# A change to a kernel

A Trainium2 kernel in raw Bass. Each change is traced through the code before it is run; then its result is given, and at the end why.

## The inputs

From the reference program:

~~~python
kernel_name = 'mk_audio_tower_d1_tok_audfeat512_r4_8d91f5'
~~~

The reference program's inputs, by name, type and shape:

~~~text
x: float32 [64, 196, 96]
L0_tok_kv_w: float32 [1152, 96]
L0_tok_kv_g: float32 [1152]
L0_tok_kv_b: float32 [1152]
L0_tok_kv_m: float32 [1152]
L0_tok_kv_v: float32 [1152]
L0_tok_q_w: float32 [384, 96]
L0_tok_q_g: float32 [384]
L0_tok_q_b: float32 [384]
L0_tok_q_m: float32 [384]
L0_tok_q_v: float32 [384]
L0_tok_proj_w: float32 [128, 768]
L0_tok_proj_g: float32 [128]
L0_tok_proj_b: float32 [128]
L0_tok_proj_m: float32 [128]
L0_tok_proj_v: float32 [128]
L0_tok_attention_biases: float32 [12, 196]
L0_tok_bias_idxs: int32 [49, 196]
L0_attn_W_Q: float32 [128, 128]
L0_attn_W_K: float32 [128, 128]
L0_attn_W_V: float32 [128, 128]
L0_attn_W_G: float32 [128, 128]
L0_attn_W_O: float32 [128, 128]
L0_attn_gn_weight: float32 [128]
L0_attn_gn_bias: float32 [128]
L0_ffn_gate_w: float32 [128, 16]
L0_ffn_w1: float32 [16, 128, 512]
L0_ffn_b1: float32 [16, 512]
L0_ffn_w2: float32 [16, 512, 128]
L0_ffn_b2: float32 [16, 128]
L0_ffn_sw1: float32 [128, 512]
L0_ffn_sb1: float32 [512]
L0_ffn_sw2: float32 [512, 128]
L0_ffn_sb2: float32 [128]
~~~

## The kernel

This version passes the check below. Parts that the changes do not touch are left out, as marked.

~~~python
import math
from contextlib import ExitStack
import numpy as np
import concourse.bass as bass
from concourse import mybir
F32 = mybir.dt.float32
BF16 = mybir.dt.bfloat16
I32 = mybir.dt.int32
ALU = mybir.AluOpType
ACT = mybir.ActivationFunctionType
AX = mybir.AxisListType
ds = bass.ds
B, RES, STRIDE = 64, 14, 2
N = RES * RES
NQ = (RES // STRIDE) ** 2
C = 96
CA = C + 1
H, KD, VD = 12, 32, 64
DH = H * VD
NOFF = N
HALF = N // 2
ROWS = H * NQ
CH = 5
CR = -(-ROWS // CH)
D = 128
T2 = 2 * NQ
NP = B // 2
T = B * NQ
EPS = 1e-5
RH, RD = 8, 16
TG = 4
NG = NP // TG
GT = TG * T2
E = 16
HID = 512
HC = HID // 128
CAP = T // E
TH = CAP // 2
EC = 8
ROW = D + E
SA, SB_ = -(-CAP // 16), 16
SLOTS = SA * SB_
RING = 4
EG = 8
def chunk_rows(c):
    return min(CR, ROWS - c * CR)
def build(nc, d, out):
    with ExitStack() as ctx:
        tok_scope = ExitStack()
        scope = [ctx]
        def sb(name, shape, dt=F32):
            return scope[0].enter_context(nc.sbuf_tensor(name, shape, dt))
        def sem(name):
            return ctx.enter_context(nc.semaphore(name))
        psum = ctx.enter_context(nc.psum_tensor("psum", [128, 8, 512], F32))
        bank = [psum[:, k, :] for k in range(8)]
        s_bank, t_bank, m_bank = bank[0:3], bank[3:5], bank[5:8]
        prob_rows = nc.dram_tensor("prob_rows", [T, ROW], F32).ap()
        list_d = nc.dram_tensor("list_scratch", [E, SLOTS], F32).ap()
        bias_d = nc.dram_tensor("bias_scratch", [3, H, NQ * N], F32).ap()
# ... lines 61 to 70 left out
        before = sb("before", [128, 128])
        iota_slot = sb("iota_slot", [T2, SB_])
        tok_col = sb("tok_col", [T2, 1])
        tile_num = sb("tile_num", [T2, TG, EC])
        diag = sb("diag", [EG * SA, EG, SB_])
        h_all = sb("h_all", [T2, NP, D])
        scope[0] = tok_scope
        iota_off = sb("iota_off", [HALF, 2])
        bias_cols = sb("bias_cols", [HALF, 2, H])
        q_w = sb("q_w", [KD, H, C])
        k_w = sb("k_w", [KD, H, C])
        par_qk = sb("par_qk", [KD, 4, 2 * H])
        s_qk = sb("s_qk", [KD, 2, 2 * H])
# ... lines 84 to 86 left out
        NV = (DH + D) // 128
# ... lines 88 to 102 left out
        bias_neg = sb("bias_neg", [CR, CH, N])
        bias_low = sb("bias_low", [CR, 2, CH, N])
# ... lines 105 to 118 left out
        scope[0] = ctx
        hn_t = sb("hn_t", [D, T])
        hn_g = [sb(f"hn_g{p}", [D, GT]) for p in range(2)]
        rows = sb("rows", [T2, NP, ROW])
        logit = sb("logit", [T2, NP, E])
        lmax, lsum = sb("lmax", [T2, NP]), sb("lsum", [T2, NP])
        stats = sb("stats", [T2, TG, 6])
        mean_var = sb("mean_var", [T2, TG, 2])
        rstd = sb("rstd", [T2, TG])
        ln = sb("ln", [T2, TG, D])
        stats2 = sb("stats2", [T2, TG, 6])
        mean_var2 = sb("mean_var2", [T2, TG, 2])
        mean_all, rstd_all = sb("mean_all", [T2, NP]), sb("rstd_all", [T2, NP])
        hn = [sb(f"hn{p}", [T2, TG, D]) for p in range(2)]
        ret_scope = ExitStack()
        scope[0] = ret_scope
        ln_t = sb("ln_t", [D, GT])
        k_t = sb("k_t", [D, GT])
# ... lines 137 to 178 left out
        b2 = [sb(f"b2{p}", [TH, D]) for p in range(RING)]
        ehid = [sb(f"ehid{p}", [128, HC, CAP]) for p in range(2)]
        y = [[sb(f"y{p}{s}", [TH, D]) for s in range(2)] for p in range(RING)]
        small_in, wts2_in = sem("small_in"), sem("wts2_in")
        names = ("step ln_step gn_step stat_step var_ready std_ready ln_ready lt_ready lt_copied q_ready k_ready k_copied vg_ready vg_copied qm_made "
                 "sa_ready sb_ready sb_copied sa_done sb_done pv_ready ret_copied c_ready sq_ready gvar_ready gstd_ready gn_ready "
                 "pool_step z_done zs_ready zt_ready zt_copied wo_ready h2_done stats_done sb2_added l_var l_std hn_ready hnt_ready hnt_copied hng_copied "
                 "rows_copied lg_ready lg_done lx_ready le_ready pr_ready xp_ready xp_copied sh_ready sh_gelu shy_ready shy_taken out_ready "
                 "cnt_ready tot_ready col_ready off_ready slot_ready slot_taken hot_ready made_a made_b slots_split place_ready tile_even tile_odd list_ready list_done lr_ready lr_done "
                 "table_out list_out list_in idx_copied tt_ready tt_copied eh_ready eh_gelu ey_ready ey_taken y_done "
                 "scattered").split()
        (step, ln_step, gn_step, stat_step, var_ready, std_ready, ln_ready, lt_ready, lt_copied, q_ready, k_ready, k_copied, vg_ready, vg_copied, qm_made,
         sa_ready, sb_ready, sb_copied, sa_done, sb_done, pv_ready, ret_copied, c_ready, sq_ready, gvar_ready, gstd_ready, gn_ready,
         pool_step, z_done, zs_ready, zt_ready, zt_copied, wo_ready, h2_done, stats_done, sb2_added, l_var, l_std, hn_ready, hnt_ready, hnt_copied, hng_copied,
         rows_copied, lg_ready, lg_done, lx_ready, le_ready, pr_ready, xp_ready, xp_copied, sh_ready, sh_gelu, shy_ready, shy_taken, out_ready,
         cnt_ready, tot_ready, col_ready, off_ready, slot_ready, slot_taken, hot_ready, made_a, made_b, slots_split, place_ready, tile_even, tile_odd, list_ready, list_done, lr_ready, lr_done,
         table_out, list_out, list_in, idx_copied, tt_ready, tt_copied, eh_ready, eh_gelu, ey_ready, ey_taken, y_done,
         scattered) = (sem(n) for n in names)
        out_sent = [sem(f"out_sent{p}") for p in range(2)]
        tok_in = [sem(f"tok_in{p}") for p in range(RING)]
# ... lines 199 to 202 left out
        bias_back = sem("bias_back")
# ... lines 204 to 209 left out
        bank_read, parts_done = sem("bank_read"), sem("parts_done")
# ... lines 211 to 223 left out
        h_ready, h_copied = sem("h_ready"), sem("h_copied")
        dve_waited, pool_waited = sem("dve_waited"), sem("pool_waited")
        idx_flat = d["idx"].rearrange("q k -> (q k)")
        W7 = 7 * N
        def row_of_h(g):
            return h_all[:, g, :]
        with nc.Block() as block:
# ... lines 231 to 242 left out
                def load_x(i, p):
                    sp.dma_start(x_t[p][0:C, :], d["x_t"][:, ds(i * 2 * N, 2 * N)]).then_inc(x_in[p], 16)
                    sp.dma_start(x_n[p][:, :, 0:C],
                                 d["x"][ds(i * 2, 2)].rearrange("b (s p) c -> p (b s) c", s=2)).then_inc(x_in[p], 16)
# ... lines 247 to 261 left out
                             (before, "before"), (iota_slot, "iota_slot"), (tok_col, "tok_col"), (tile_num, "tile_num"), (diag, "diag")):
# ... lines 263 to 273 left out
                def load_expert(e, p):
                    sp.dma_start(w1[p][:], d["w1"][ds(e, 1)].rearrange("e d h -> (e d) h")).then_inc(ew_in[p], 16)
                    sp.dma_start(w2[p][:], d["w2"][ds(e, 1)].rearrange("e k c n -> (e k) c n")).then_inc(ew_in[p], 16)
                    sp.dma_start(b1[p][:], d["b1"][ds(e, 1)].rearrange("e k c -> (e k) c")).then_inc(ew_in[p], 16)
                    sp.dma_start(b2[p][:], d["b2"][ds(e, 1)].rearrange("e n -> (e n)").partition_broadcast(TH)).then_inc(ew_in[p], 16)
# ... lines 279 to 295 left out
            def _(pool):
# ... lines 297 to 306 left out
                def decay_b(g, u, first=False):
                    k = TG * g + u
                    pool.wait_ge(sb_copied, k + 1)
                    if not (first and u < 2):
                        pool.wait_ge(pv_ready, k - 1)
                    nc.gpsimd.tensor_tensor(sc[u % 2][:, RH // 2:RH, :], sc_tmp[:], decay[:, RH // 2:RH, :], ALU.mult).then_inc(sb_done, 1)
                def squares(g):
                    pool.wait_ge(c_ready, g + 1)
                    nc.gpsimd.tensor_tensor(ret_sq[:], ret_c[:], ret_c[:], ALU.mult).then_inc(sq_ready, 1)
                def gate_input(g):
                    pool.wait_ge(gn_ready, g + 1)
                    nc.gpsimd.tensor_tensor(ret_n[:], ret_n[:], gn_w[:].unsqueeze(1).to_broadcast([T2, TG, D]), ALU.mult).then_inc(pool_step, 1)
                    pool.wait_ge(pool_step, 2 * g + 1)
                    nc.gpsimd.tensor_tensor(ret_n[:], ret_n[:], gn_b[:].unsqueeze(1).to_broadcast([T2, TG, D]), ALU.add).then_inc(pool_step, 1)
                    pool.wait_ge(pool_step, 2 * g + 2)
                    zg = gate_all[:, ds(TG * g, TG), :]
                    nc.gpsimd.tensor_tensor(zg, ret_n[:], zg, ALU.add).then_inc(z_done, 1)
                for u in range(TG):
                    decay_b(0, u, first=True)
# ... lines 326 to 330 left out
                    decay_b(g, 3)
                    gate_input(g - 1)
                squares(NG - 1)
                gate_input(NG - 1)
                with pool.Fori(0, NG // 2) as j:
                    for p in range(2):
                        pool.wait_ge(hn_ready, 2 * j + p + 1)
                        nc.gpsimd.tensor_copy(rows[:, ds(TG * (2 * j + p), TG), 0:D], hn[p][:]).then_inc(rows_copied, 1)
                nc.gpsimd.tensor_tensor(h_all[:], h_all[:], sb2[:].unsqueeze(1).to_broadcast([T2, NP, D]), ALU.add).then_inc(sb2_added, 1)
                def add_residual(g, p):
                    pool.wait_ge(shy_taken, g + 1)
                    nc.gpsimd.tensor_tensor(out_g[p][:], out_g[p][:], h_all[:, ds(TG * g, TG), :], ALU.add).then_inc(out_ready, 1)
                pool.wait_ge(sb2_added, 1)
                with pool.Fori(0, NG // 2) as j:
                    for p in range(2):
                        add_residual(2 * j + p, p)
                for j in range(1, TG, 2):
                    pool.wait_ge(made_a, j + 1)
                    nc.gpsimd.tensor_tensor(hot_at[:, j].rearrange("p c e a -> p c (e a)"), hot_a[:, j].rearrange("p c e a -> p c (e a)"),
                                            tile_num[:, j, :].unsqueeze(2).to_broadcast([T2, EC, E * SA]), ALU.mult).then_inc(tile_odd, 1)
                def gather(p):
                    for s in range(2):
                        nc.gpsimd.indirect_dma_start(out=tok[p][s][:], out_offset=None, in_=prob_rows,
                                                     in_offset=bass.IndirectOffsetOnAxis(ap=idx_from[p][:, s:s + 1], axis=0)).then_inc(tok_in[p], 16)
                pool.wait_ge(table_out, 16)
                pool.wait_ge(idx_copied, RING)
                for e in range(RING - 1):
                    gather(e)
                for p in range(2):
                    pool.wait_ge(out_sent[p], 16 * NG // 2)
                def before_scattered(e):
                    if not (isinstance(e, int) and e == 0):
                        pool.wait_ge(scattered, 32 * e)
                def scatter(e, p):
                    pool.wait_ge(y_done, 2 * e + 2)
                    pool.sem_inc(pool_waited, 1)
                    for s in range(2):
                        nc.gpsimd.indirect_dma_start(out=out, out_offset=bass.IndirectOffsetOnAxis(ap=idx_to[p][:, s:s + 1], axis=0),
                                                     in_=y[p][s][:], in_offset=None, compute_op=ALU.add).then_inc(scattered, 16)
                def step_expert(e, p):
                    gather((p - 1) % RING)
                    before_scattered(e)
                    scatter(e, p)
# ... lines 374 to 383 left out
            def _(act):
# ... lines 385 to 396 left out
                def exps(k, kp):
                    for c in range(CH):
                        m = chunk_rows(c)
                        act.wait_ge(ttr_done, CH * k + c + 1)
                        nc.scalar.activation(probs[0:m, kp, c, :], probs[0:m, kp, c, :], ACT.Exp,
                                             bias=neg_max[0:m, kp, c:c + 1], scale=-1.0).then_inc(exp_done, 1)
                def copy_px(k, b, banks):
                    for a in range(2):
                        act.wait_ge(px_ready, 2 * k + a + 1)
                        nc.scalar.copy(px_t[:, a * 6:(a + 1) * 6, b * NQ:(b + 1) * NQ],
                                       m_bank[banks[a]][0:CA, 0:6 * NQ].rearrange("p (h q) -> p h q", h=6)).then_inc(px_copied, 1)
                def copy_at(i):
                    for a in range(2):
                        act.wait_ge(at_ready, 2 * i + a + 1)
                        nc.scalar.copy(a_t[:, 3 * a:3 * a + 3, :],
                                       m_bank[1 + a][:, 0:3 * T2].rearrange("p (c t) -> p c t", c=3)).then_inc(at_copied, 1)
                def relu(i):
                    act.wait_ge(o_read, 2 * i + 2)
                    nc.scalar.activation(o_u[:], o_sb[:], ACT.Relu, bias=three[:, 0:1]).then_inc(u_ready, 1)
                def body(i, first=False, last=False):
                    exps(2 * i + 1, 1)
                    if not first:
                        relu(i - 1)
                    copy_px(2 * i, 0, (0, 1))
                    if not last:
                        exps(2 * i + 2, 0)
                    copy_px(2 * i + 1, 1, (0, 2))
                    if not first:
                        copy_at(i - 1)
                exps(0, 0)
                body(0, first=True)
                with act.Fori(1, NP - 1) as i:
                    body(i)
                body(NP - 1, last=True)
                relu(NP - 1)
                copy_at(NP - 1)
                act.wait_ge(h_copied, NP)
                def root_ln(n):
                    act.wait_ge(var_ready, n + 1)
                    nc.scalar.activation(rstd[:], rstd[:], ACT.Sqrt).then_inc(std_ready, 1)
                def scores_b(g, u, first=False):
                    k = TG * g + u
                    act.wait_ge(sb_ready, k + 1)
                    if not (first and u < 1):
                        act.wait_ge(sb_done, k)
                    nc.scalar.copy(sc_tmp[:], bank[6][0:T2, 0:GT].rearrange("p (h t) -> p h t", h=TG)).then_inc(sb_copied, 1)
                def copy_lt(g):
                    act.wait_ge(lt_ready, g + 1)
                    nc.scalar.copy(ln_t[:], bank[0][:, 0:GT]).then_inc(lt_copied, 1)
                def copy_k(g):
                    act.wait_ge(k_ready, g + 1)
                    nc.scalar.copy(k_t[:], bank[2][:, 0:GT]).then_inc(k_copied, 1)
                def copy_vg(g):
                    for a in range(2):
                        act.wait_ge(vg_ready, 2 * g + a + 1)
                        vg = bank[3 + a][0:T2, :].rearrange("p (u v) -> p u v", u=2)
                        nc.scalar.copy(v_sb[:, 2 * a:2 * a + 2, :], vg[:, :, 0:D])
                        nc.scalar.copy(gate_all[:, ds(TG * g + 2 * a, 2), :], vg[:, :, D:2 * D]).then_inc(vg_copied, 1)
                def copy_ret(g, first=False):
                    act.wait_ge(pv_ready, TG * g + TG)
                    if not first:
                        act.wait_ge(c_ready, g)
                    nc.scalar.copy(ret[:], bank[7][0:T2, :].rearrange("p (h r) -> p h r", r=RD)).then_inc(ret_copied, 1)
                def root_gn(g):
                    act.wait_ge(gvar_ready, g + 1)
                    nc.scalar.activation(gstd[:], gstd[:], ACT.Sqrt).then_inc(gstd_ready, 1)
                def retention(g, first=False, last=False):
                    scores_b(g, 0, first)
                    scores_b(g, 1)
                    scores_b(g, 2)
                    if not last:
                        root_ln(g + 1)
                    scores_b(g, 3)
                    if not last:
                        copy_lt(g + 1)
                    if not first:
                        root_gn(g - 1)
                    copy_ret(g, first)
                    if not last:
                        copy_k(g + 1)
                        copy_vg(g + 1)
                root_ln(0)
                copy_lt(0)
                copy_k(0)
                copy_vg(0)
                retention(0, first=True)
                with act.Fori(1, NG - 1) as g:
                    retention(g)
                retention(NG - 1, last=True)
                root_gn(NG - 1)
                def silu(g, p):
                    act.wait_ge(z_done, g + 1)
                    nc.scalar.activation(z[p][:], gate_all[:, ds(TG * g, TG), :], ACT.Silu).then_inc(zs_ready, 1)
                def copy_zt(g, p, first=False):
                    act.wait_ge(zt_ready, g + 1)
                    if not first:
                        act.wait_ge(wo_ready, g - 1)
                    nc.scalar.copy(z_t[p][:], bank[0][:, 0:GT]).then_inc(zt_copied, 1)
                silu(0, 0)
                silu(1, 1)
                for g in range(2):
                    copy_zt(g, g, first=True)
                    silu(g + 2, g)
                with act.Fori(1, NG // 2 - 1) as j:
                    for p in range(2):
                        copy_zt(2 * j + p, p)
                        silu(2 * j + p + 2, p)
                copy_zt(NG - 2, 0)
                copy_zt(NG - 1, 1)
                act.wait_ge(l_var, 1)
                nc.scalar.activation(rstd_all[:], rstd_all[:], ACT.Sqrt).then_inc(l_std, 1)
                def copy_hnt(g, p, first=False):
                    act.wait_ge(hnt_ready, g + 1)
                    if not first:
                        act.wait_ge(lg_ready, g - 1)
                    nc.scalar.copy(hn_g[p][:], bank[2 * p][:, 0:GT]).then_inc(hng_copied, 1)
                    nc.scalar.copy(hn_t[:, ds(GT * g, GT)], bank[2 * p][:, 0:GT]).then_inc(hnt_copied, 1)
                def take_logits(g, p):
                    act.wait_ge(lg_ready, g + 1)
                    nc.scalar.copy(logit[:, ds(TG * g, TG), :], bank[1 + 2 * p][0:T2, 0:TG * E].rearrange("p (u e) -> p u e", u=TG)).then_inc(lg_done, 1)
                copy_hnt(0, 0, True)
                copy_hnt(1, 1, True)
# ... lines 519 to 526 left out
                def gelu_shared(g, p, first=False):
                    for c in range(HC):
                        act.wait_ge(sh_ready, HC * g + c + 1)
                        if c == 0 and not first:
                            act.wait_ge(shy_ready, g - 1)
                        nc.scalar.activation(hid[p][:, c, :], bank[c][:, 0:GT], ACT.Gelu_apprx_tanh, bias=sb1[:, c:c + 1]).then_inc(sh_gelu, 1)
                def take_shared(g, p, first=False):
                    act.wait_ge(shy_ready, g + 1)
                    if not first:
                        act.wait_ge(out_sent[p], 16 * ((g - p) // 2) if isinstance(g, int) else 8 * (g - p))
                    nc.scalar.copy(out_g[p][:], bank[5 + 2 * p][0:T2, :].rearrange("p (u c) -> p u c", u=TG)).then_inc(shy_taken, 1)
# ... lines 538 to 551 left out
                def copy_tt(e, p):
                    act.wait_ge(tt_ready, e + 1)
                    nc.scalar.copy(tok_t[p][:], bank[0][:, 0:CAP]).then_inc(tt_copied, 1)
                def gelu_expert(e, p):
                    for c in range(HC):
                        act.wait_ge(eh_ready, 2 * e + c // 2 + 1)
                        nc.scalar.activation(ehid[p % 2][:, c, :], bank[1 + c // 2][:, (c % 2) * CAP:(c % 2 + 1) * CAP], ACT.Gelu_apprx_tanh,
                                             bias=b1[p][:, c:c + 1]).then_inc(eh_gelu, 1)
# ... lines 560 to 569 left out
            def _(dve):
                done = [0]
                def setup(ins):
                    done[0] += 1
                    ins.then_inc(set_dve, 1)
                    return done[0]
# ... lines 576 to 641 left out
                def add_bias(k, kp, first=False, chunks=range(CH)):
                    if not first and 0 in chunks:
                        dve.wait_ge(t_ready, 3 * k - 3)
                    for c in chunks:
                        m = chunk_rows(c)
                        if c % 2 == 0:
                            dve.wait_ge(s_ready, 3 * k + c // 2 + 1)
                            dve.sem_inc(dve_waited, 1)
                        ins = nc.vector.tensor_tensor_reduce(
                            out=probs[0:m, kp, c, :], in0=s_bank[c // 2][0:m, (c % 2) * N:(c % 2 + 1) * N],
                            in1=bias_neg[0:m, c, :], scale=1.0, scalar=3.0e38, op0=ALU.add, op1=ALU.min,
                            accum_out=neg_max[0:m, kp, c:c + 1])
                        ins.then_inc(ttr_done, 1)
                def copy_pt(k, kk, t):
                    if True:
                        w = chunk_cols(t)
                        dve.wait_ge(t_ready, 3 * k + t + 1)
                        nc.vector.tensor_copy(p_t[:, :, 2 * CR * t:2 * CR * t + w],
                                              t_bank[(3 * kk + t) % 2][0:HALF, 0:4 * CR].rearrange("p (s r) -> p s r", s=2)[:, :, 0:w]).then_inc(pt_copied, 1)
                def copy_g(i, g):
                    if True:
                        dve.wait_ge(g_ready, 3 * i + g + 1)
                        nc.vector.tensor_copy(g_t[:, :, 4 * g * NQ:4 * (g + 1) * NQ].rearrange("p b (h q) -> p h b q", h=4),
                                              m_bank[g][0:CA, 0:4 * T2].rearrange("p (h b q) -> p h b q", h=4, b=2)).then_inc(g_copied, 1)
                def take_o(i, first=False):
                    for a in range(2):
                        o = m_bank[a][0:T2, 0:6 * (VD + 1)].rearrange("p (h e) -> p h e", h=6)
                        dve.wait_ge(o_ready, 2 * i + a + 1)
                        nc.vector.reciprocal(o_rec[:, a, :], o[:, :, VD]).then_inc(o_rec_done, 1)
                        dve.wait_ge(o_rec_done, 2 * i + a + 1)
                        if a == 0 and not first:
                            dve.wait_ge(a_ready, i)
                        nc.vector.tensor_tensor(o_sb[:, a * 6 * VD:(a + 1) * 6 * VD].rearrange("p (h e) -> p h e", h=6),
                                                o[:, :, 0:VD], o_rec[:, a, :].unsqueeze(2).to_broadcast([T2, 6, VD]), ALU.mult).then_inc(o_read, 1)
                def take_h(i):
                    dve.wait_ge(h_ready, i + 1)
                    nc.vector.tensor_tensor(row_of_h(i), m_bank[2][0:T2, 0:D], proj_shift[:], ALU.add).then_inc(h_copied, 1)
                def hard_swish(i, first=False):
                    dve.wait_ge(u_ready, i + 1)
                    if not first:
                        dve.wait_ge(at_ready, 2 * i)
                    nc.vector.scalar_tensor_tensor(out=o_a[:], in0=o_u[:], scalar=6.0, in1=o_sb[:], op0=ALU.min, op1=ALU.mult).then_inc(a_ready, 1)
                def body(i, first=False, second=False, last=False):
                    add_bias(2 * i + 1, 1, first=first)
                    copy_pt(2 * i, 0, 0)
                    copy_pt(2 * i, 0, 1)
                    if not last:
                        copy_g(i + 1, 0)
                        copy_g(i + 1, 1)
                    copy_pt(2 * i, 0, 2)
                    if not last:
                        copy_g(i + 1, 2)
                    for t in range(2):
                        copy_pt(2 * i + 1, 1, t)
                    if not last:
                        add_bias(2 * i + 2, 0, chunks=range(0, 2))
                    copy_pt(2 * i + 1, 1, 2)
                    if not last:
                        add_bias(2 * i + 2, 0, chunks=range(2, CH))
                    if not first:
                        hard_swish(i - 1, first=second)
                    take_o(i, first=first)
                    if not first:
                        take_h(i - 1)
                for g in range(3):
                    copy_g(0, g)
                dve.wait_ge(bias_back, 96)
                for part in range(2):
                    nc.vector.tensor_tensor(bias_neg[:, 0:CH - 1], bias_neg[:, 0:CH - 1], bias_low[:, part, 0:CH - 1], ALU.add).then_inc(parts_done, 1)
                    m = chunk_rows(CH - 1)
                    nc.vector.tensor_tensor(bias_neg[0:m, CH - 1], bias_neg[0:m, CH - 1], bias_low[0:m, part, CH - 1], ALU.add).then_inc(parts_done, 1)
                    dve.wait_ge(parts_done, 6 + 2 * (part + 1))
                add_bias(0, 0, first=True)
                body(0, first=True)
                body(1, second=True)
                with dve.Fori(2, NP - 1) as i:
                    body(i)
                body(NP - 1, last=True)
                hard_swish(NP - 1)
                take_h(NP - 1)
                dve.wait_ge(wts2_in, WTS2)
                LN1 = 2 * TG + 1
                GN1 = 4
                def moments(g):
                    for u in range(TG):
                        nc.vector.bn_stats(stats[:, u, :], h_all[:, ds(TG * g + u, 1), :].rearrange("p a c -> p (a c)")).then_inc(ln_step, 1)
                    dve.wait_ge(ln_step, LN1 * g + TG)
                    dve.sem_inc(dve_waited, 1)
                    for u in range(TG):
                        nc.vector.bn_aggr(mean_var[:, u, :], stats[:, u, :]).then_inc(ln_step, 1)
                    dve.wait_ge(ln_step, LN1 * g + 2 * TG)
                    nc.vector.tensor_scalar_add(rstd[:], mean_var[:, :, 1], EPS).then_inc(var_ready, 1)
                def normalise(g, first=False):
                    dve.wait_ge(std_ready, g + 1)
                    nc.vector.reciprocal(rstd[:], rstd[:]).then_inc(ln_step, 1)
                    dve.wait_ge(ln_step, LN1 * g + LN1)
                    if not first:
                        dve.wait_ge(lt_ready, g)
                    for u in range(TG):
                        ins = nc.vector.tensor_scalar(ln[:, u, :], h_all[:, ds(TG * g + u, 1), :].rearrange("p a c -> p (a c)"),
                                                      mean_var[:, u, 0:1], rstd[:, u:u + 1], ALU.subtract, ALU.mult)
                    ins.then_inc(ln_ready, 1)
                def group_norm_a(g):
                    dve.wait_ge(ret_copied, g + 1)
                    nc.vector.tensor_reduce(gmean[:], ret[:], AX.X, ALU.add).then_inc(gn_step, 1)
                    dve.wait_ge(gn_step, GN1 * g + 1)
                    nc.vector.tensor_scalar(gmean[:], gmean[:], 1.0 / RD, None, ALU.mult).then_inc(gn_step, 1)
                    dve.wait_ge(gn_step, GN1 * g + 2)
                    nc.vector.tensor_tensor(ret_c[:], ret[:], gmean[:].unsqueeze(2).to_broadcast([T2, TG * RH, RD]), ALU.subtract).then_inc(c_ready, 1)
                def group_norm_b(g):
                    dve.wait_ge(sq_ready, g + 1)
                    nc.vector.tensor_reduce(gstd[:], ret_sq[:], AX.X, ALU.add).then_inc(gn_step, 1)
                    dve.wait_ge(gn_step, GN1 * g + 3)
                    nc.vector.tensor_scalar(gstd[:], gstd[:], 1.0 / RD, EPS, ALU.mult, ALU.add).then_inc(gvar_ready, 1)
                def group_norm_c(g, first=False):
                    dve.wait_ge(gstd_ready, g + 1)
                    nc.vector.reciprocal(gstd[:], gstd[:]).then_inc(gn_step, 1)
                    dve.wait_ge(gn_step, GN1 * g + 4)
                    if not first:
                        dve.wait_ge(z_done, g)
                    nc.vector.tensor_tensor(ret_n[:].rearrange("p u (h r) -> p (u h) r", h=RH), ret_c[:],
                                            gstd[:].unsqueeze(2).to_broadcast([T2, TG * RH, RD]), ALU.mult).then_inc(gn_ready, 1)
                def spread_q(g, u, first=False):
                    k = TG * g + u
                    if u == 0:
                        dve.wait_ge(q_ready, g + 1)
                    if not (first and u < 2):
                        dve.wait_ge(sb_ready, k - 1)
                    nc.vector.tensor_tensor(q_heads[u % 2][:], bank[1][:, u * T2:(u + 1) * T2].unsqueeze(1).to_broadcast([D, RH, T2]),
                                            head_mask[:].unsqueeze(2).to_broadcast([D, RH, T2]), ALU.mult).then_inc(qm_made, 1)
                def decay_a(g, u, first=False):
                    k = TG * g + u
                    dve.wait_ge(sa_ready, k + 1)
                    if not (first and u < 2):
                        dve.wait_ge(pv_ready, k - 1)
                    nc.vector.tensor_tensor(sc[u % 2][:, 0:RH // 2, :], bank[5][0:T2, 0:GT].rearrange("p (h t) -> p h t", h=TG),
                                            decay[:, 0:RH // 2, :], ALU.mult).then_inc(sa_done, 1)
                def retention(g, first=False, second=False, last=False):
                    decay_a(g, 0, first)
                    spread_q(g, 2)
                    decay_a(g, 1, first)
                    if not first:
                        group_norm_a(g - 1)
                    spread_q(g, 3)
                    decay_a(g, 2)
                    if not last:
                        moments(g + 1)
                    decay_a(g, 3)
                    if not last:
                        normalise(g + 1)
                    if not first:
                        group_norm_b(g - 1)
                        group_norm_c(g - 1, second)
                    if not last:
                        spread_q(g + 1, 0)
                        spread_q(g + 1, 1)
                moments(0)
                normalise(0, first=True)
                spread_q(0, 0, first=True)
                spread_q(0, 1, first=True)
                retention(0, first=True)
                retention(1, second=True)
                with dve.Fori(2, NG - 1) as g:
                    retention(g)
                retention(NG - 1, last=True)
                group_norm_a(NG - 1)
                group_norm_b(NG - 1)
                group_norm_c(NG - 1)
                STAT = 2 * TG
                def residual(g, p):
                    dve.wait_ge(wo_ready, g + 1)
                    hg = h_all[:, ds(TG * g, TG), :]
                    nc.vector.tensor_tensor(hg, bank[1 + 2 * p][0:T2, :].rearrange("p (u c) -> p u c", u=TG), hg, ALU.add).then_inc(h2_done, 1)
                def moments2(g):
                    dve.wait_ge(h2_done, g + 1)
                    dve.sem_inc(dve_waited, 1)
                    for u in range(TG):
                        nc.vector.bn_stats(stats2[:, u, :], h_all[:, ds(TG * g + u, 1), :].rearrange("p a c -> p (a c)")).then_inc(stat_step, 1)
                    dve.wait_ge(stat_step, STAT * g + TG)
                    dve.sem_inc(dve_waited, 1)
                    for u in range(TG):
                        nc.vector.bn_aggr(mean_var2[:, u, :], stats2[:, u, :]).then_inc(stat_step, 1)
                    dve.wait_ge(stat_step, STAT * g + 2 * TG)
                    nc.vector.tensor_copy(mean_all[:, ds(TG * g, TG)], mean_var2[:, :, 0])
                    nc.vector.tensor_scalar_add(rstd_all[:, ds(TG * g, TG)], mean_var2[:, :, 1], EPS).then_inc(stats_done, 1)
                residual(0, 0)
                residual(1, 1)
                moments2(0)
                with dve.Fori(1, NG // 2) as j:
                    for p in range(2):
                        residual(2 * j + p, p)
                        moments2(2 * j + p - 1)
                moments2(NG - 1)
                dve.wait_ge(stats_done, NG)
                dve.sem_inc(l_var, 1)
                dve.wait_ge(l_std, 1)
                nc.vector.reciprocal(rstd_all[:], rstd_all[:]).then_inc(stats_done, 1)
                dve.wait_ge(stats_done, NG + 1)
                def second_norm(g, p, first=False):
                    if not first:
                        dve.wait_ge(rows_copied, g - 1)
                        dve.wait_ge(hnt_ready, g - 1)
                    for u in range(TG):
                        ins = nc.vector.tensor_scalar(hn[p][:, u, :], h_all[:, ds(TG * g + u, 1), :].rearrange("p a c -> p (a c)"),
                                                      mean_all[:, ds(TG * g + u, 1)], rstd_all[:, ds(TG * g + u, 1)], ALU.subtract, ALU.mult)
                    ins.then_inc(hn_ready, 1)
                second_norm(0, 0, True)
                second_norm(1, 1, True)
# ... lines 850 to 854 left out
                def then(ins):
                    m[0] += 1
                    ins.then_inc(step, 1)
                    dve.wait_ge(step, m[0])
# ... lines 859 to 876 left out
                SEARCH = 7
# ... lines 878 to 922 left out
                def one_hot(j, o, a, w, made):
                    nc.vector.tensor_tensor(o[:, j], a[:, j, :].rearrange("p (e c) -> p c e", e=E).unsqueeze(3).to_broadcast([T2, EC, E, w]),
                                            iota_slot[:, 0:w].unsqueeze(1).unsqueeze(1).to_broadcast([T2, EC, E, w]), ALU.is_equal).then_inc(made, 1)
# ... lines 926 to 945 left out
                def copy_idx(o, e):
                    for s in range(2):
                        ins = nc.vector.tensor_copy(o[:, s:s + 1], idx_all[:, ds(e + E * s, 1)])
                    return ins
# ... lines 950 to 981 left out
                def spread_scale(k):
                    b0, b1 = (bank[2], bank[3]) if k == 0 else (bank[0], bank[1])
                    for o, lo, hi in ((b0[:, 0:384], 0, 3), (b1[:, 0:384], 3, 6), (b0[:, 384:512], 6, 7)):
                        ins = nc.tensor.matmul(o, ones[:], s_diag[:, k, lo:hi, :].rearrange("p a b -> p (a b)"), start=True, stop=True)
                    ins.then_inc(scale_ready, 1)
# ... lines 987 to 1056 left out
                def turn_a(i, a):
                    if a == 0:
                        pe.wait_ge(a_ready, i + 1)
                    for c in range(3):
                        ins = nc.tensor.transpose(m_bank[1 + a][:, c * T2:(c + 1) * T2], o_a[:, (3 * a + c) * 128:(3 * a + c + 1) * 128], ident[0:T2, 0:T2])
                    ins.then_inc(at_ready, 1)
                def project(i):
                    pe.wait_ge(at_copied, 2 * i + 2)
                    for c in range(DH // 128):
                        ins = nc.tensor.matmul(m_bank[2][0:T2, 0:D], a_t[:, c, :], proj[:, c, :], start=(c == 0), stop=(c == DH // 128 - 1))
                    ins.then_inc(h_ready, 1)
# ... lines 1068 to 1075 left out
                def body(i, p, first=False, last=False):
                    s_product(2 * i + 1, 1, p)
                    turn_probs(2 * i, 0, 0, first=first, groups=range(0, 2))
                    if not last:
                        g_product(i + 1, 0, 1 - p)
                        g_product(i + 1, 1, 1 - p)
                    turn_probs(2 * i, 0, 0, groups=range(2, 3))
                    if not last:
                        g_product(i + 1, 2, 1 - p)
                    def before_px0(a):
                        if not last:
                            pe.wait_ge(g_copied, 3 * (i + 1) + 1 + a)
                        else:
                            pe.wait_ge(o_read, 2 * i - 1 + a)
                    px_product(2 * i, 0, p, (0, 1), before_px0)
                    turn_probs(2 * i + 1, 1, 3, groups=range(0, 2))
                    if not last:
                        pe.wait_ge(g_copied, 3 * (i + 1) + 3)
                        s_product(2 * i + 2, 0, 1 - p, chunks=range(0, 2))
                    turn_probs(2 * i + 1, 1, 3, groups=range(2, 3))
                    if not last:
                        s_product(2 * i + 2, 0, 1 - p, chunks=range(2, CH))
                    def before_px1(a):
                        if a == 0:
                            pe.wait_ge(px_copied, 4 * i + 1)
                        elif last:
                            pe.wait_ge(h_copied, i - 1)
                    px_product(2 * i + 1, 1, p, (0, 2), before_px1)
                    if not first:
                        pe.wait_ge(px_copied, 4 * i + 2)
                        turn_a(i - 1, 0)
                    o_product(i, 0, first)
                    if not first:
                        pe.wait_ge(px_copied, 4 * i + 4)
                        turn_a(i - 1, 1)
                    o_product(i, 1, first)
                    if not first:
                        project(i - 1)
# ... lines 1114 to 1133 left out
                def turn_ln(g):
                    pe.wait_ge(ln_ready, g + 1)
                    for u in range(TG):
                        ins = nc.tensor.transpose(bank[0][:, u * T2:(u + 1) * T2], ln[:, u, :], ident[0:T2, 0:T2])
                    ins.then_inc(lt_ready, 1)
                def queries_keys(g, first=False):
                    pe.wait_ge(lt_copied, g + 1)
                    if not first:
                        pe.wait_ge(qm_made, TG * g)
                    nc.tensor.matmul(bank[1][:, 0:GT], w_q[:], ln_t[:], start=True, stop=True).then_inc(q_ready, 1)
                    nc.tensor.matmul(bank[2][:, 0:GT], w_k[:], ln_t[:], start=True, stop=True).then_inc(k_ready, 1)
                def values_gate(g):
                    for a in range(2):
                        for u in range(2):
                            ins = nc.tensor.matmul(bank[3 + a][0:T2, u * 2 * D:(u + 1) * 2 * D], ln_t[:, (2 * a + u) * T2:(2 * a + u + 1) * T2], w_vg[:],
                                                   start=True, stop=True)
                        ins.then_inc(vg_ready, 1)
# ... lines 1151 to 1172 left out
                def retention(g, first=False, last=False):
                    scores(g, 0, first)
                    scores(g, 1)
                    values(g, 0, first)
                    scores(g, 2)
                    values(g, 1)
                    scores(g, 3)
                    values(g, 2)
                    if not last:
                        turn_ln(g + 1)
                    values(g, 3)
                    if not last:
                        queries_keys(g + 1)
                        values_gate(g + 1)
# ... lines 1187 to 1193 left out
                def turn_z(g, p, first=False):
                    pe.wait_ge(zs_ready, g + 1)
                    if not first:
                        pe.wait_ge(zt_copied, g)
                    for u in range(TG):
                        ins = nc.tensor.transpose(bank[0][:, u * T2:(u + 1) * T2], z[p][:, u, :], ident[0:T2, 0:T2])
                    ins.then_inc(zt_ready, 1)
                def out_projection(g, p, first=False):
                    pe.wait_ge(zt_copied, g + 1)
                    if not first:
                        pe.wait_ge(h2_done, g - 1)
                    for u in range(TG):
                        ins = nc.tensor.matmul(bank[1 + 2 * p][0:T2, u * D:(u + 1) * D], z_t[p][:, u * T2:(u + 1) * T2], w_o[:], start=True, stop=True)
                    ins.then_inc(wo_ready, 1)
# ... lines 1208 to 1253 left out
                    def total(q):
                        pe.wait_ge(cnt_ready, 2 * g + q + 1)
                        nc.tensor.matmul(bank[6][:, 0:3], same_expert[:], cnt[:], start=True, stop=True).then_inc(tot_ready, 1)
# ... lines 1257 to 1305 left out
                def turn_tok(e, p):
                    pe.wait_ge(tok_in[p], 32 * (e // RING + 1) if isinstance(e, int) else (32 // RING) * (e - p) + 32)
                    for s in range(2):
                        ins = nc.tensor.transpose(bank[0][:, s * TH:(s + 1) * TH], tok[p][s][:, 0:D], ident[0:TH, 0:TH])
                    ins.then_inc(tt_ready, 1)
# ... lines 1311 to 1347 left out
WTS2 = 19 * 16
AUG_STEPS = 16
DIAG_STEPS = 18
SETUP_STEPS = 27
def chunk_cols(t):
    return sum(chunk_rows(c) for c in range(2 * t, min(2 * t + 2, CH)))
def constants():
# ... lines 1355 to 1362 left out
    return {
# ... lines 1364 to 1367 left out
        "iota_slot": np.tile(np.arange(SB_, dtype=f), (T2, 1)),
        "tok_col": np.arange(T2, dtype=f)[:, None],
        "tile_num": np.tile((TG * np.arange(EC)[None, :] + np.arange(TG)[:, None]).astype(f)[None], (T2, 1, 1)),
        "diag": np.repeat((np.arange(EG * SA)[:, None] // SA == np.arange(EG)[None, :]).astype(f)[:, :, None], SB_, 2),
    }
def kernel(**inputs):
# ... lines 1374 to 1378 left out
    def per_head(name, lo, hi):
        return a["L0_tok_kv_" + name].reshape(H, KD + VD)[:, lo:hi]
# ... lines 1381 to 1405 left out
    for name, v in arrays.items():
        v = np.ascontiguousarray(v)
        feed[f"in_{name}_dram"] = v
        d[name] = nc.dram_tensor(f"in_{name}_dram", v.shape, _mybir.dt.from_np(v.dtype), kind="ExternalInput").ap()
    out = nc.dram_tensor("out_dram", (T, D), F32, kind="ExternalOutput").ap()
# ... lines 1411 to 1414 left out
~~~

## The check

Each version is built for the chip and then run in the instruction-level simulator with its race detector on. The run must end, and the outputs must be finite and agree with the reference within bounds. A version can fail by a data race, a semaphore race, a deadlock, NaN or inf, wrong values, a read of memory that it has not written, or a refusal by the build. The simulator fills memory that was never written with NaN and refuses most reads of bytes that still belong to an earlier tile.

## Change 1, to the kernel above

~~~diff
--- before.py
+++ after.py
@@ -74,6 +74,10 @@
         tile_num = sb("tile_num", [T2, TG, EC])
         diag = sb("diag", [EG * SA, EG, SB_])
         h_all = sb("h_all", [T2, NP, D])
+        stats = sb("stats", [T2, TG, 6])
+        mean_var = sb("mean_var", [T2, TG, 2])
+        rstd = sb("rstd", [T2, TG])
+        ln = sb("ln", [T2, TG, D])
         scope[0] = tok_scope
         iota_off = sb("iota_off", [HALF, 2])
         bias_cols = sb("bias_cols", [HALF, 2, H])
@@ -122,12 +126,8 @@
         rows = sb("rows", [T2, NP, ROW])
         logit = sb("logit", [T2, NP, E])
         lmax, lsum = sb("lmax", [T2, NP]), sb("lsum", [T2, NP])
-        stats = sb("stats", [T2, TG, 6])
-        mean_var = sb("mean_var", [T2, TG, 2])
-        rstd = sb("rstd", [T2, TG])
-        ln = sb("ln", [T2, TG, D])
         stats2 = sb("stats2", [T2, TG, 6])
-        mean_var2 = sb("mean_var2", [T2, TG, 2])
+        mean_var2 = [sb(f"mean_var2{p}", [T2, TG, 2]) for p in range(2)]
         mean_all, rstd_all = sb("mean_all", [T2, NP]), sb("rstd_all", [T2, NP])
         hn = [sb(f"hn{p}", [T2, TG, D]) for p in range(2)]
         ret_scope = ExitStack()
@@ -182,14 +182,14 @@
         small_in, wts2_in = sem("small_in"), sem("wts2_in")
         names = ("step ln_step gn_step stat_step var_ready std_ready ln_ready lt_ready lt_copied q_ready k_ready k_copied vg_ready vg_copied qm_made "
                  "sa_ready sb_ready sb_copied sa_done sb_done pv_ready ret_copied c_ready sq_ready gvar_ready gstd_ready gn_ready "
-                 "pool_step z_done zs_ready zt_ready zt_copied wo_ready h2_done stats_done sb2_added l_var l_std hn_ready hnt_ready hnt_copied hng_copied "
+                 "pool_step z_done zs_ready zt_ready zt_copied wo_ready h2_done stats_done aggr_done sb2_added l_var l_std hn_ready hnt_ready hnt_copied hng_copied "
                  "rows_copied lg_ready lg_done lx_ready le_ready pr_ready xp_ready xp_copied sh_ready sh_gelu shy_ready shy_taken out_ready "
                  "cnt_ready tot_ready col_ready off_ready slot_ready slot_taken hot_ready made_a made_b slots_split place_ready tile_even tile_odd list_ready list_done lr_ready lr_done "
                  "table_out list_out list_in idx_copied tt_ready tt_copied eh_ready eh_gelu ey_ready ey_taken y_done "
                  "scattered").split()
         (step, ln_step, gn_step, stat_step, var_ready, std_ready, ln_ready, lt_ready, lt_copied, q_ready, k_ready, k_copied, vg_ready, vg_copied, qm_made,
          sa_ready, sb_ready, sb_copied, sa_done, sb_done, pv_ready, ret_copied, c_ready, sq_ready, gvar_ready, gstd_ready, gn_ready,
-         pool_step, z_done, zs_ready, zt_ready, zt_copied, wo_ready, h2_done, stats_done, sb2_added, l_var, l_std, hn_ready, hnt_ready, hnt_copied, hng_copied,
+         pool_step, z_done, zs_ready, zt_ready, zt_copied, wo_ready, h2_done, stats_done, aggr_done, sb2_added, l_var, l_std, hn_ready, hnt_ready, hnt_copied, hng_copied,
          rows_copied, lg_ready, lg_done, lx_ready, le_ready, pr_ready, xp_ready, xp_copied, sh_ready, sh_gelu, shy_ready, shy_taken, out_ready,
          cnt_ready, tot_ready, col_ready, off_ready, slot_ready, slot_taken, hot_ready, made_a, made_b, slots_split, place_ready, tile_even, tile_odd, list_ready, list_done, lr_ready, lr_done,
          table_out, list_out, list_in, idx_copied, tt_ready, tt_copied, eh_ready, eh_gelu, ey_ready, ey_taken, y_done,
@@ -334,6 +334,13 @@
                 gate_input(NG - 1)
                 with pool.Fori(0, NG // 2) as j:
                     for p in range(2):
+                        g = 2 * j + p
+                        pool.wait_ge(aggr_done, g + 1)
+                        pool.sem_inc(pool_waited, 1)
+                        nc.gpsimd.tensor_copy(mean_all[:, ds(TG * g, TG)], mean_var2[p][:, :, 0])
+                        nc.gpsimd.tensor_copy(rstd_all[:, ds(TG * g, TG)], mean_var2[p][:, :, 1]).then_inc(stats_done, 1)
+                with pool.Fori(0, NG // 2) as j:
+                    for p in range(2):
                         pool.wait_ge(hn_ready, 2 * j + p + 1)
                         nc.gpsimd.tensor_copy(rows[:, ds(TG * (2 * j + p), TG), 0:D], hn[p][:]).then_inc(rows_copied, 1)
                 nc.gpsimd.tensor_tensor(h_all[:], h_all[:], sb2[:].unsqueeze(1).to_broadcast([T2, NP, D]), ALU.add).then_inc(sb2_added, 1)
@@ -429,11 +436,12 @@
                     body(i)
                 body(NP - 1, last=True)
                 relu(NP - 1)
-                copy_at(NP - 1)
-                act.wait_ge(h_copied, NP)
                 def root_ln(n):
                     act.wait_ge(var_ready, n + 1)
                     nc.scalar.activation(rstd[:], rstd[:], ACT.Sqrt).then_inc(std_ready, 1)
+                root_ln(0)
+                copy_at(NP - 1)
+                act.wait_ge(h_copied, NP)
                 def scores_b(g, u, first=False):
                     k = TG * g + u
                     act.wait_ge(sb_ready, k + 1)
@@ -475,7 +483,6 @@
                     if not last:
                         copy_k(g + 1)
                         copy_vg(g + 1)
-                root_ln(0)
                 copy_lt(0)
                 copy_k(0)
                 copy_vg(0)
@@ -483,7 +490,6 @@
                 with act.Fori(1, NG - 1) as g:
                     retention(g)
                 retention(NG - 1, last=True)
-                root_gn(NG - 1)
                 def silu(g, p):
                     act.wait_ge(z_done, g + 1)
                     nc.scalar.activation(z[p][:], gate_all[:, ds(TG * g, TG), :], ACT.Silu).then_inc(zs_ready, 1)
@@ -494,9 +500,11 @@
                     nc.scalar.copy(z_t[p][:], bank[0][:, 0:GT]).then_inc(zt_copied, 1)
                 silu(0, 0)
                 silu(1, 1)
-                for g in range(2):
-                    copy_zt(g, g, first=True)
-                    silu(g + 2, g)
+                copy_zt(0, 0, first=True)
+                copy_zt(1, 1, first=True)
+                root_gn(NG - 1)
+                silu(2, 0)
+                silu(3, 1)
                 with act.Fori(1, NG // 2 - 1) as j:
                     for p in range(2):
                         copy_zt(2 * j + p, p)
@@ -703,23 +711,6 @@
                     take_o(i, first=first)
                     if not first:
                         take_h(i - 1)
-                for g in range(3):
-                    copy_g(0, g)
-                dve.wait_ge(bias_back, 96)
-                for part in range(2):
-                    nc.vector.tensor_tensor(bias_neg[:, 0:CH - 1], bias_neg[:, 0:CH - 1], bias_low[:, part, 0:CH - 1], ALU.add).then_inc(parts_done, 1)
-                    m = chunk_rows(CH - 1)
-                    nc.vector.tensor_tensor(bias_neg[0:m, CH - 1], bias_neg[0:m, CH - 1], bias_low[0:m, part, CH - 1], ALU.add).then_inc(parts_done, 1)
-                    dve.wait_ge(parts_done, 6 + 2 * (part + 1))
-                add_bias(0, 0, first=True)
-                body(0, first=True)
-                body(1, second=True)
-                with dve.Fori(2, NP - 1) as i:
-                    body(i)
-                body(NP - 1, last=True)
-                hard_swish(NP - 1)
-                take_h(NP - 1)
-                dve.wait_ge(wts2_in, WTS2)
                 LN1 = 2 * TG + 1
                 GN1 = 4
                 def moments(g):
@@ -741,6 +732,27 @@
                         ins = nc.vector.tensor_scalar(ln[:, u, :], h_all[:, ds(TG * g + u, 1), :].rearrange("p a c -> p (a c)"),
                                                       mean_var[:, u, 0:1], rstd[:, u:u + 1], ALU.subtract, ALU.mult)
                     ins.then_inc(ln_ready, 1)
+                for g in range(3):
+                    copy_g(0, g)
+                dve.wait_ge(bias_back, 96)
+                for part in range(2):
+                    nc.vector.tensor_tensor(bias_neg[:, 0:CH - 1], bias_neg[:, 0:CH - 1], bias_low[:, part, 0:CH - 1], ALU.add).then_inc(parts_done, 1)
+                    m = chunk_rows(CH - 1)
+                    nc.vector.tensor_tensor(bias_neg[0:m, CH - 1], bias_neg[0:m, CH - 1], bias_low[0:m, part, CH - 1], ALU.add).then_inc(parts_done, 1)
+                    dve.wait_ge(parts_done, 6 + 2 * (part + 1))
+                add_bias(0, 0, first=True)
+                body(0, first=True)
+                body(1, second=True)
+                with dve.Fori(2, NP - 1) as i:
+                    body(i)
+                dve.wait_ge(h_copied, TG)
+                dve.sem_inc(dve_waited, 1)
+                moments(0)
+                body(NP - 1, last=True)
+                hard_swish(NP - 1)
+                normalise(0, first=True)
+                take_h(NP - 1)
+                dve.wait_ge(wts2_in, WTS2)
                 def group_norm_a(g):
                     dve.wait_ge(ret_copied, g + 1)
                     nc.vector.tensor_reduce(gmean[:], ret[:], AX.X, ALU.add).then_inc(gn_step, 1)
@@ -795,8 +807,6 @@
                     if not last:
                         spread_q(g + 1, 0)
                         spread_q(g + 1, 1)
-                moments(0)
-                normalise(0, first=True)
                 spread_q(0, 0, first=True)
                 spread_q(0, 1, first=True)
                 retention(0, first=True)
@@ -806,34 +816,38 @@
                 retention(NG - 1, last=True)
                 group_norm_a(NG - 1)
                 group_norm_b(NG - 1)
-                group_norm_c(NG - 1)
-                STAT = 2 * TG
+                STAT = TG
                 def residual(g, p):
                     dve.wait_ge(wo_ready, g + 1)
                     hg = h_all[:, ds(TG * g, TG), :]
                     nc.vector.tensor_tensor(hg, bank[1 + 2 * p][0:T2, :].rearrange("p (u c) -> p u c", u=TG), hg, ALU.add).then_inc(h2_done, 1)
-                def moments2(g):
+                def moments2(g, p, first=False):
                     dve.wait_ge(h2_done, g + 1)
+                    if not (isinstance(g, int) and g < 2):
+                        dve.wait_ge(stats_done, g - 1)
                     dve.sem_inc(dve_waited, 1)
                     for u in range(TG):
                         nc.vector.bn_stats(stats2[:, u, :], h_all[:, ds(TG * g + u, 1), :].rearrange("p a c -> p (a c)")).then_inc(stat_step, 1)
                     dve.wait_ge(stat_step, STAT * g + TG)
                     dve.sem_inc(dve_waited, 1)
                     for u in range(TG):
-                        nc.vector.bn_aggr(mean_var2[:, u, :], stats2[:, u, :]).then_inc(stat_step, 1)
-                    dve.wait_ge(stat_step, STAT * g + 2 * TG)
-                    nc.vector.tensor_copy(mean_all[:, ds(TG * g, TG)], mean_var2[:, :, 0])
-                    nc.vector.tensor_scalar_add(rstd_all[:, ds(TG * g, TG)], mean_var2[:, :, 1], EPS).then_inc(stats_done, 1)
+                        ins = nc.vector.bn_aggr(mean_var2[p][:, u, :], stats2[:, u, :])
+                    ins.then_inc(aggr_done, 1)
                 residual(0, 0)
                 residual(1, 1)
-                moments2(0)
-                with dve.Fori(1, NG // 2) as j:
+                group_norm_c(NG - 1)
+                moments2(0, 0)
+                residual(2, 0)
+                moments2(1, 1)
+                residual(3, 1)
+                moments2(2, 0)
+                with dve.Fori(2, NG // 2) as j:
                     for p in range(2):
                         residual(2 * j + p, p)
-                        moments2(2 * j + p - 1)
-                moments2(NG - 1)
+                        moments2(2 * j + p - 1, 1 - p)
+                moments2(NG - 1, 1)
                 dve.wait_ge(stats_done, NG)
-                dve.sem_inc(l_var, 1)
+                nc.vector.tensor_scalar_add(rstd_all[:], rstd_all[:], EPS).then_inc(l_var, 1)
                 dve.wait_ge(l_std, 1)
                 nc.vector.reciprocal(rstd_all[:], rstd_all[:]).then_inc(stats_done, 1)
                 dve.wait_ge(stats_done, NG + 1)
~~~

### Trace

1. The hunks in order.
- `stats`, `mean_var`, `rstd`, `ln` move from the later `ctx` area to before `scope[0] = tok_scope`.
- `mean_var2` becomes a pair.
- Semaphore `aggr_done` is added to both name lists.
- Pool gains a loop that copies `mean_var2[p]` into `mean_all` and `rstd_all` and increments `stats_done`.
- ACT: `root_ln(0)` goes before `copy_at(NP - 1)`; `root_gn(NG - 1)` goes after `copy_zt(1, 1)`, with `silu(2)` and `silu(3)` after it.
- DVE: the `moments`/`normalise` definitions move up; `moments(0)` runs before the last `body`, `normalise(0)` before `take_h(NP - 1)` and before the `wts2_in` wait.
- DVE: `group_norm_c(NG - 1)` moves behind `residual(0)` and `residual(1)`; `STAT` becomes TG; `moments2` is peeled; EPS is added once over `rstd_all`.

2. Constants: NP = 32, TG = 4, NG = 8, LN1 = 9, GN1 = 4. The moved tiles take 96 + 32 + 16 + 2048 = 2192 bytes per partition beside the tok tiles, and the pair adds 32. The tok total is partly left out, so no sum can be formed. `names` and its unpacking tuple gain `aggr_done` at the same position, after `stats_done`. Tile names `mean_var20` and `mean_var21` are new.

3. Does the early write of `ln` or `rstd` land on a live tok tile? They are now entered into `ctx` before any tok tile, beside `h_all`, so their bytes are not ones the token scope gives back. That is what lets them be written during the last `body`.

4. `moments(0)` reads `h_all[:, 0..3]`. The writer is `take_h(i)`, called in `body(i + 1)`; after the loop ends at i = 30, `take_h(29)` has been issued. `dve.wait_ge(h_copied, TG)` asks for 4, so tiles 0 to 3 have completed. `ln_step` goes to 4, then 8; the waits are LN1*0 + 4 and 8. `var_ready` becomes 1. `normalise(0)` adds one and waits for 9. `moments(1)` waits 9 + 4 = 13. The counts agree.

5. Is there a cycle around `root_ln(0)`? DVE runs `body(31)` (`o_read` reaches 64), `hard_swish(31)` (waits `u_ready` 32), then `normalise(0)` (waits `std_ready` 1). ACT runs `relu(31)` (waits `o_read` 64), `root_ln(0)` (waits `var_ready` 1, issued before `body(31)`), then `copy_at(31)`. PE turns after `a_ready` 32, and `project(31)` follows `at_copied` 64. `take_h(31)` waits `h_ready` 32. Nothing in that chain needs a later DVE step, so no cycle.

6. `ln_ready` used to stand behind `take_h(31)` and `wts2_in`; what relied on that?
- PSUM: `turn_ln(0)` writes bank 0, whose last `add_bias` readers are earlier on DVE. Bank 7, read by `take_h(31)`, is written by `values`, which needs decayed scores; `decay_a` is issued after `take_h` on DVE.
- SBUF: `copy_lt(0)` writes `ln_t` after `act.wait_ge(h_copied, NP)`, still present.
- Weights: `queries_keys(0)` reads `w_q` and `w_k`, and waits `lt_copied`. That no longer carries DVE's `dve.wait_ge(wts2_in, WTS2)`. A wait of PE's own would sit in the PE lines before `turn_ln`, which are left out. `wts2_in` is one semaphore that any engine can await, but the printed lines do not show it on PE. This remains a risk, not a finding.
- `head_mask` and `decay` are read by `spread_q` and `decay_a`, both still after the DVE wait.

7. `root_gn(7)` on ACT waits `gvar_ready` 8, from `group_norm_b(7)`, which DVE issues before `residual(0)`. `silu(2)` therefore does not depend on any residual. `residual(1)` needs `wo_ready` 2, hence `zt_copied` 2, which ACT produces before `root_gn(7)`. Even if PE turns z of group 2 before projecting group 1, `silu(2)` needs only `z_done` 3 and that root. `silu(2, 0)` overwrites `z[0]` after `copy_zt(0)` has seen `zt_ready` 1. `group_norm_c(7)` waits `gstd_ready` 8, `gn_step` 32 and `z_done` 7. Pool's `gate_input(7)` then gives `z_done` 8, in time for `silu(7)` in the j = 2 trip.

8. `moments2` order: groups 0, 1, 2, then j = 2 gives 3 and 4, j = 3 gives 5 and 6, then 7. Slots: explicit 0, 1, 0; in the loop `1 - p` gives 1 for odd groups and 0 for even; last is 1. Residuals: 0, 1, 2, 3, then 4 to 7. `stat_step` is incremented four times per group, and the wait 4g + 4 gives 4, 8, up to 32. All agree.

9. `mean_var2[p]` reuse: group 2 waits `stats_done` 1, meaning Pool has read group 0; group 3 waits 2; group 7 waits 6, which covers group 5. Pool increments on its second copy only. Each Q7 core takes its own partitions in order, and the instruction completes once all eight cores finish, so the first copy is finished too. Groups 0 and 1 are first uses.

10. Is `stats2` overwritten under `bn_aggr`? The wait on the aggregation count is gone. For group 1, `h2_done` 2 was met earlier, so between `bn_aggr` of group 0 and the next `bn_stats` there is queue order plus `residual(2)`. This is a write after a read on one engine. The Trainium skill calls VectorE's queue strict FIFO and shows stale data for a read after a write without a semaphore. Here the old reads precede the new writes in the in-order stream, with a large `residual` of 512 elements between, so the new values cannot reach the old aggregation. The true read after write, `stats2` into `bn_aggr`, keeps its `stat_step` wait. A detector demanding a semaphore here too would be the residual risk.

11. Pool waits `aggr_done` g + 1; the increment is on the fourth `bn_aggr` and the earlier three precede it in the FIFO. Pool reads SBUF only, fp32 to fp32, legal. Deadlock: DVE `moments2(2)` needs Pool's first copies, which follow `gate_input(7)`, whose `gn_ready` 8 is issued before `moments2(0)`. Closed.

12. The tail: `stats_done` reaches 8 only through Pool. DVE then adds EPS to all of `rstd_all`, raising `l_var`; ACT takes the root; DVE takes the reciprocal and makes `stats_done` 9, waiting NG + 1 = 9. DVE's increment follows all of Pool's, so no wait can be met by a different one. `mean_all` is complete by the same count. Arithmetic is unchanged: variance plus EPS, root, reciprocal. Every column 0 to 31 is written before it is read.

13. No printed line shows a fault. The riskiest new access is the Pool/DVE exchange over `mean_var2[p]`, closed by `dve.wait_ge(stats_done, g - 1)` and `pool.wait_ge(aggr_done, g + 1)`. The open points are PE's own wait for the second weights, in omitted lines, and the FIFO-only order on `stats2`; either would show as a data race. The forecast is a pass.

Verdict before the run: it passes the check (chance of passing: 73 in 100).

### Result

The version failed with a data race.

~~~text
RaceCondition: Single-core race (core 0)
WRITE(stats2) without proper synchronization with prior op READ(stats2) which is DVE instruction #1429, but this WRITE is only synchronized with DVE instructions through #1428.
Prior Instruction I-2174 : DVE BNStatsAggregate out=[dt.float32@mean_var20_set:[[8, 98], [1, 2]]] in=[dt.float32@stats2_set:[[24, 98], [1, 6]]] 
Current Instruction I-2182 : DVE BNStats out=[dt.float32@stats2_set:[[24, 98], [1, 6]]] in=[dt.float32@h_all_set+512:[[4096, 98], [1, 128]]]  update:S[stat_step]++1
~~~

## Trying a fix

Step 10 names this hazard but trusts FIFO order: `READ(stats2)`, instruction #1429 (I-2174), is group 0's first `bn_aggr`; `WRITE(stats2)`, I-2182, is group 1's first `bn_stats`, ordered only through #1428. Restore a completion wait before every group after 0; existing `aggr_done` can supply its count g, with no further semaphore needed.

~~~diff
--- before.py
+++ after.py
@@ -826,4 +826,6 @@
                     if not (isinstance(g, int) and g < 2):
                         dve.wait_ge(stats_done, g - 1)
+                    if not (isinstance(g, int) and g == 0):
+                        dve.wait_ge(aggr_done, g)
                     dve.sem_inc(dve_waited, 1)
                     for u in range(TG):
~~~

Before group g rewrites `stats2`, `aggr_done` g shows that the fourth `bn_aggr` of group g - 1 has completed, and the three before it in the same queue. All counted increments come from earlier DVE instructions, so no cycle arises, and no space or increment count changes. The remaining risk is a later fault hidden so far, chiefly in Pool's exchange over `mean_var2` or its `stats_done` count; both look closed. Chance of passing: 88 in 100.

The patched version passed the check.

The run confirms that a wait for `aggr_done` g before group g's `bn_stats` cures the reported race; all of change 1 stays, though no hunk of it was tested alone, and the patched version was not run on a chip. `dve.wait_ge(aggr_done, g + 1)` at the end of `moments2` would be another place.

## Why change 1 failed

The message gives the case: this VectorE write after a read needs a wait or an explicit drain between the two. The passing kernel's `dve.wait_ge(stat_step, STAT * g + 2 * TG)` supplied it. Group 2 would race too (not run): `stats_done` 1 covers only group 0's aggregation. The Trainium skill gives VectorE a strict FIFO queue and measures stale data for a read after a write without a semaphore. What the run shows here is a missing order found by the detector; no run shows a wrong value, so the patch is shown only to supply that order.

The trace in hindsight. Step 10 found the exact pair, then closed it: "the new values cannot reach the old aggregation". It answered for the hardware's queue, while the check is a detector that counts semaphore synchronisation; the detector's demand was left as "the residual risk".

The printed code showed the needed pattern. `moments` counts its `bn_aggr` in `ln_step` and waits `LN1 * g + 2 * TG` before anything later reuses `stats`. The old `moments2` did the same with `stat_step`. Listing what the removed wait ordered gives the fault at group 1.

Step 10 also stopped at group 1. Setting step 9's `stats_done` values beside `stats2` would have shown group 2 open as well.

Step 13 called a pass with this open, and its "No printed line shows a fault" is false: the single `stats2` and the deleted wait are both in printed code. Its other open point, PE and the second weights, is no fault in the simulator: the patched version keeps the early `normalise(0)` and passes.

To carry over. When a change removes a same-engine wait because its read-after-write consumer moved to another engine, check what buffer reuse that wait also ordered. In this raw kernel the detector asks for a semaphore on a VectorE write after read, and FIFO order does not satisfy it.
